# A change to a kernel

A Trainium2 kernel in raw Bass. Each change is traced through the code before it is run; then its result is given, and at the end why.

## The inputs

From the reference program:

~~~python
kernel_name = 'mk_seq_preln_d1_jaxref_r4_f6ece6'
~~~

The reference program's inputs, by name, type and shape:

~~~text
L0_attn_x: float32 [2, 2048, 256]
L0_attn_W1q: float32 [256, 256]
L0_attn_b1q: float32 [256]
L0_attn_W2q: float32 [256, 256]
L0_attn_b2q: float32 [256]
L0_attn_W1k: float32 [256, 256]
L0_attn_b1k: float32 [256]
L0_attn_W2k: float32 [256, 256]
L0_attn_b2k: float32 [256]
L0_attn_W1v: float32 [256, 256]
L0_attn_b1v: float32 [256]
L0_attn_W2v: float32 [256, 256]
L0_attn_b2v: float32 [256]
L0_attn_ln_w: float32 [256]
L0_attn_ln_b: float32 [256]
L0_ffn_tile_sigs: float32 [8, 32]
L0_ffn_W: float32 [8, 256, 256]
L0_ffn_b: float32 [8, 256]
~~~

## The kernel

This version passes the check below. Parts that the changes do not touch are left out, as marked.

~~~python
from contextlib import ExitStack
import concourse.bass as bass
from concourse import mybir
F32 = mybir.dt.float32
F32R = mybir.dt.float32r
I32 = mybir.dt.int32
ALU = mybir.AluOpType
ACT = mybir.ActivationFunctionType
AX_X = mybir.AxisListType.X
P = 128
NB = 2
T = 2048
C = 256
KC = C // P
GT = 512
CH = GT // P
PER = T // GT
STEPS = NB * PER
LAST = STEPS - 1
NT = 8
# ... lines 21 to 23 left out
NJ = T // P
# ... lines 25 to 30 left out
AHEAD, AMID = 6, 9
CLASSES = PER
# ... lines 33 to 36 left out
Q, K, V = range(3)
SPLITS = PER * CH - 1
XR = 3
# ... lines 40 to 43 left out
def mk_seq_kernel(nc, x, w1, w2, bias_cols, rows3, sigs2, ffn_w, ffn_b, pe, out):
# ... lines 45 to 48 left out
    with ExitStack() as ctx:
        def sb(name, shape, dt=F32):
            return ctx.enter_context(nc.sbuf_tensor(name, shape, dt))
        def ps(name):
            return ctx.enter_context(nc.psum_tensor(name, [P, 512], F32))
        def sem(name):
            return ctx.enter_context(nc.semaphore(name))
# ... lines 56 to 60 left out
        b2c = b_cols[:, 3:5]
# ... lines 62 to 64 left out
        ident = sb("ident", [P, P])
        tril = sb("tril", [P, P])
        half = sb("half", [P, CH])
        eps = sb("eps", [P, CH])
        reads = ExitStack()
        xt = [reads.enter_context(nc.sbuf_tensor(f"xt{i}", [P, CH, C], F32)) for i in range(2)]
        reads.close()
        XB = 4
        xb_all = sb("xb", [P, XB, 2, C], F32R)
        xres = [sb(f"xres{i}", [P, CH, ROW]) for i in range(XR)]
        xn = sb("xn", [P, CH, C])
        st1 = sb("st1", [P, CH, 6])
        mv1 = sb("mv1", [P, CH, 2])
        ve1 = sb("ve1", [P, CH])
        rs1 = sb("rs1", [P, CH])
        nm1 = sb("nm1", [P, CH])
        sh1 = sb("sh1", [P, CH])
        h32 = sb("h32", [P, 6, GT])
# ... lines 83 to 90 stand in the diff
        scT = sb("scT", [P, 2, GT], F32R)
        state = sb("state", [P, 2, KC * C], F32R)
        cen = sb("cen", [P, CH, C])
        o_junk = sb("o_junk", [P, CH, C], mybir.dt.bfloat16)
        sq2 = sb("sq2", [P, CH])
        w_mean = sb("w_mean", [P, KC])
        b_mean = sb("b_mean", [P, 1])
        st2 = sb("st2", [P, CH, 6])
        mv2 = sb("mv2", [P, CH, 2])
        ve2 = sb("ve2", [P, CH])
        rs2 = sb("rs2", [P, CH])
        st3 = sb("st3", [P, CH, 6])
        mv3 = sb("mv3", [P, CH, 2])
        ve3 = sb("ve3", [P, CH])
        nm3 = sb("nm3", [P, CH])
        ring = [ps(f"ring{i}") for i in range(3)]
        sc_ps = ps("sc_ps")
# ... lines 108 to 133 left out
        xnT_lo = sem("xnT_lo")
        gelu = sem("gelu")
        h_hi = sem("h_hi")
        h_lo_dve = sem("h_lo_dve")
        q_hi = sem("q_hi")
        q_lo = sem("q_lo")
        eye_set = sem("eye_set")
        k_hi = sem("k_hi")
        k_lo = sem("k_lo")
        v_sum = sem("v_sum")
        v_hi = sem("v_hi")
        v_lo = sem("v_lo")
        ktok_hi = sem("ktok_hi")
# ... lines 147 to 152 stand in the diff
        s_ready = sem("s_ready")
        s_hi = sem("s_hi")
        s_lo = sem("s_lo")
        o_stat = sem("o_stat")
        o_aggr = sem("o_aggr")
        o_cen = sem("o_cen")
        o_sq = sem("o_sq")
        w_even = sem("w_even")
        b_even = sem("b_even")
        var2 = sem("var2")
        rstd2 = sem("rstd2")
        x1_made = sem("x1_made")
        stat3 = sem("stat3")
# ... lines 166 to 197 left out
        wide = carve(2 * CLASSES * NT * NJ)
        chosen = wide.rearrange("p (a j t) -> p a j t", a=2 * CLASSES, t=NT)
# ... lines 200 to 224 left out
        hT = attention.enter_context(nc.sbuf_tensor("hT", [P, 6, 2, GT], F32R))
        peT = hT[0:2 * DP, 0:2].rearrange("p m a n -> p (m a n)")
        attention.close()
        H_ROWS = 6 * GT // ROW
        T_ROWS = 12 * GT // ROW
# ... lines 230 to 240 left out
        def t_bank(n):
            return sc_ps if n < AHEAD else ring[1]
        def pair_t(m):
            return [ring[0], sc_ps, ring[1]][m % 3]
        Y_BANKS = 5
        def pair_y(m):
            return [ring[2], w_ps, o_ps[1], s_ps, o_ps[0]][m % Y_BANKS]
        def pair_xb(m, a):
            if m % XB < 2:
                return xnT[:, m % XB].rearrange("p k n -> p (k n)")[:, a * GT:a * GT + GT]
            return xb_all[:, m % XB * 2 - 4:m % XB * 2 - 2].rearrange("p r a n -> p (r a n)")[:, a * GT:a * GT + GT]
        def pair_rows(m):
            i = (AMID + 2 * m) % ALL_ROWS
            if i + 2 <= H_ROWS:
                return in_h32[:, i * ROW:i * ROW + 2 * ROW].rearrange("p (b d) -> p b d", b=2)
            if i >= H_ROWS and i + 2 <= ALL_ROWS:
# ... lines 257 to 266 stand in the diff
        last_o = [o_ps[0], o_ps[1], s_ps, o_ps[0]]
        def dense_rows(e):
            return xres[LAST % XR][:, CH - DENSE + e, :]
        rconst = sem("rconst")
        tiles_in = sem("tiles_in")
        rv = sem("rv")
        rp = sem("rp")
        tile_less = sem("tile_less")
        tile_set = sem("tile_set")
        ones_set = sem("ones_set")
        wf_t = sem("wf_t")
        wf_hi = sem("wf_hi")
        wf_lo = sem("wf_lo")
# ... lines 280 to 294 left out
        def cols(c):
            return slice(c * P, (c + 1) * P)
# ... lines 297 to 308 left out
        def _(sp):
# ... lines 310 to 319 left out
            for i, w in enumerate((w1[Q], w1[K], w1[V], w2[Q], w2[K], w2[V])):
# ... lines 321 to 370 left out
        def _(te):
            def mm3(o, lhs, rhs, start=True, stop=True, check=False):
                n = len(lhs)
                for k in range(n):
                    for i, (a, c) in enumerate(SPLIT):
                        last = te.matmul(o, lhs[k][a], rhs[k][c], start=start and k == 0 and i == 0,
                                         stop=stop and k == n - 1 and i == 2, skip_group_check=check)
                return last
            def wpair(m, k, n0, n1):
                return [w_sp[:, m, a, k, n0:n1] for a in range(2)]
            def front_transposes(s, first):
# ... lines 382 to 384 left out
                for k in range(KC):
                    for c in range(CH):
                        last = te.transpose(ring[k][:, cols(c)], xn[:, c, cols(k)], ident[:, :])
                    last.then_inc(fill, 1)
            tiles = []
            def tile_number():
                n = len(tiles)
                if n < SLOTS:
                    if n == 0:
                        te.wait_ge(tiles_in, 16)
                    tiles.append(te.value_load(tile_i[0:1, n:n + 1], min_val=0, max_val=(NT - 1) * C))
            def bank_free(s, m):
                te.wait_ge(h_lo_dve, PARTS * s + m + 1)
            def front_h(s, ms, first):
                for m in ms:
                    if 4 <= s < 8:
                        tile_number()
                        tile_number()
# ... lines 403 to 409 stand in the diff
                        if m == 0:
                            te.wait_ge(xnT_lo, 2 * s + 1 + k)
                        last = mm3(ring[(2 + m) % 3][:, :], [wpair(m // 2, k, m % 2 * P, m % 2 * P + P)],
                                   [[xnT[:, a, k, :] for a in range(2)]], start=k == 0, stop=k == KC - 1)
                    last.then_inc(fill, 1)
            def rests_made(s, which):
                te.wait_ge(h_lo_dve, PARTS * s + 2 * which + 2)
            def front_qk(s, which, first):
                rests_made(s, which)
                if first:
                    te.wait_ge(w_lo, 4 + which)
                for j in (2 * which, 2 * which + 1):
                    if j < 3:
# ... lines 423 to 425 left out
                    mm3(ring[(8 + j) % 3][:, :], [wpair(3 + which, k, j % 2 * P, j % 2 * P + P) for k in range(KC)],
                        [[hT[:, 2 * which + k, a, :] for a in range(2)] for k in range(KC)]).then_inc(fill, 1)
            def front_v(s, first):
                rests_made(s, 2)
                if first:
                    te.wait_ge(w_lo, 6)
                for j in range(2):
                    if j == 0:
                        te.wait_ge(q_lo, 2 * s + 2)
                    else:
                        te.wait_ge(k_lo, 2 * s + 1)
                    for c in (2 * j, 2 * j + 1):
                        last = mm3(ring[j][:, c % 2 * C:c % 2 * C + C],
                                   [[hT[:, 4 + k, a, cols(c)] for a in range(2)] for k in range(KC)],
                                   [wpair(5, k, 0, C) for k in range(KC)])
                    last.then_inc(fill, 1)
            def front_scores(s):
# ... lines 443 to 463 stand in the diff
                back_scores(s, c)
            def back_state(s, c):
                i = CH * s + c
                if i >= 2:
                    te.wait_ge(o_sq, i - 1)
                o = o_ps[c % 2][:, 0:C]
                seen = has_state(s, c)
                if seen:
                    te.wait_ge(s_lo, splits_before(s, c))
                    mm3(o, [q_chunk(k, c) for k in range(KC)],
                        [[state[:, a, k * C:k * C + C] for a in range(2)] for k in range(KC)], stop=False)
                if c == 0:
                    te.wait_ge(v_lo, 2 * s + 2)
# ... lines 477 to 479 left out
                if state_kept(s, c):
                    te.wait_ge(ktok_lo, CH * s + c + 1)
                    for k in range(KC):
                        last = mm3(s_ps[:, k * C:k * C + C], [[ktok[:, a, c, cols(k)] for a in range(2)]], [vs],
                                   start=False, check=True)
                    last.then_inc(s_ready, 1)
            def back_scores(s, c):
                if c == 0:
                    te.wait_ge(sc_lo, s + 1)
                mm3(o_ps[c % 2][:, 0:C], [[scT[:, a, cols(c)] for a in range(2)]],
                    [[vtok[:, a, c, :] for a in range(2)]], start=not has_state(s, c)).then_inc(o_ready, 1)
            def tile_weights(t):
# ... lines 492 to 494 left out
                for k in range(KC):
                    for o in range(KC):
                        last = te.transpose(w_ps[:, k * C + o * P:k * C + o * P + P],
                                            tile_stage[t % 2][:, o, cols(k)], ident[:, :])
                last.then_inc(wf_t, 1)
            def route_scores():
                te.wait_ge(rv, SIGNED)
                te.wait_ge(table_in, 16)
                for j in range(NJ):
                    last = te.matmul(sc_ps[:, j * NT:j * NT + NT], peT[:, cols(j)], sgn_r[:, :],
                                     start=True, stop=True)
                last.then_inc(rp, 1)
# ... lines 507 to 513 left out
            for i in range(WARM):
                te.transpose(ring[2][:, 0:P], ident[:, :], ident[:, :])
            front_transposes(0, True)
            route_scores()
            front_h(0, range(6), True)
# ... lines 519 to 524 left out
            def dense_products(e, g):
# ... lines 526 to 531 left out
                mm3(pair_y(PAIRS + i)[:, :], [[pair_xb(PAIRS, a)[:, cols(2 * e + k)] for a in range(2)] for k in range(KC)],
                    [[wf[:, a, k, 2 * g * C:2 * g * C + 2 * C] for a in range(2)] for k in range(KC)]
                    ).then_inc(dense_ps, 1)
            def last_scores(j):
# ... lines 536 to 542 left out
                last = mm3(sc_bank[j].rearrange("p (c n) -> p c n", n=P),
                           [[kT[:, a, k, cols(j)] for a in range(2)] for k in range(KC)],
                           [q_from(k, j) for k in range(KC)])
                if j != 2:
                    last.then_inc(scores, 1)
# ... lines 548 to 557 left out
            def last_out(c):
# ... lines 559 to 566 left out
                pairs.append([scT[:, a, cols(c)] for a in range(2)])
                mm3(last_o[c][:, 0:C], pairs, [[vtok[:, a, j, :] for a in range(2)] for j in range(c + 1)], start=False
                    ).then_inc(o_ready, 1)
            def slot_transposes(n):
# ... lines 571 to 579 left out
                for k in range(KC):
                    last = te.transpose(t_bank(n)[:, cols(k)], xn[:, n % CH, cols(k)], ident[:, :])
                last.then_inc(xb_t, 1)
            def slot_products(n):
# ... lines 584 to 588 left out
                mm3(w_ps[:, 0:C], [[xb_all[:, n % XB, a, cols(k)] for a in range(2)] for k in range(KC)],
                    [[wf[:, a, k, bass.ds(tiles[n], C)] for a in range(2)] for k in range(KC)]).then_inc(y_ps, 1)
            def pair_transposes(m):
# ... lines 592 to 599 left out
                for i in range(4):
                    last = te.transpose(pair_t(m)[:, cols(i)], xn[:, (AMID + 2 * m + i // 2) % CH, cols(i % 2)], ident[:, :])
                last.then_inc(xb_t, 1)
            def pair_products(m):
# ... lines 604 to 606 left out
                    te.wait_ge(diagonal, CH - 1)
                elif m == 1:
                    te.wait_ge(y_done, AMID)
                elif m < Y_BANKS:
                    te.wait_ge(o_cen, CH * STEPS)
                else:
                    te.wait_ge(y_done, AMID + m - Y_BANKS + 1)
                for h in range(2):
                    t = tiles[AMID + 2 * m + h]
                    last = mm3(pair_y(m)[:, h * C:h * C + C],
                               [[pair_xb(m, a)[:, cols(2 * h + k)] for a in range(2)] for k in range(KC)],
                               [[wf[:, a, k, bass.ds(t, C)] for a in range(2)] for k in range(KC)])
                last.then_inc(y_ps, 1)
# ... lines 620 to 628 stand in the diff
                    tile_weights(3)
                elif s > 3:
                    tile_weights(s + 1)
                else:
                    tile_weights(s)
                back_chunk(s, 2)
                front_h(s + 1, (4, 5), False)
                if s == 3:
                    tile_weights(4)
                back_chunk(s, 3)
                front_qk(s + 1, 0, False)
                front_qk(s + 1, 1, False)
                front_v(s + 1, False)
# ... lines 642 to 645 left out
            front_h(LAST, (0,), False)
            tile_weights(NT - 1)
            back_scores(s, 0)
            front_h(LAST, (1,), False)
            slot_transposes(0)
            back_chunk(s, 1)
            front_h(LAST, (2, 3), False)
# ... lines 653 to 655 left out
            front_h(LAST, (4,), False)
            slot_products(1)
            slot_transposes(2)
            front_h(LAST, (5,), False)
# ... lines 660 to 698 left out
        def _(act):
# ... lines 700 to 703 left out
            nc.scalar.activation(warm[:, :], half[:, 0:1], ACT.Gelu)
            def xnT_rounded(s):
                for k in range(KC):
                    act.wait_ge(fill, FILLS * s + 1 + k)
                    nc.scalar.copy(xnT[:, 0, k, :], ring[k][:, :]).then_inc(xnT_hi, 1)
            def hidden(s, m):
                act.wait_ge(fill, FILLS * s + 3 + m)
                full = ring[(2 + m) % 3][:, :]
                nc.scalar.activation(full, ring[(2 + m) % 3][:, :], ACT.Gelu,
                                     bias=b1c[:, m // 2, m % 2:m % 2 + 1]).then_inc(gelu, 1)
                act.wait_ge(gelu, 6 * s + m + 1)
                nc.scalar.copy(hT[:, m, 0, :], full).then_inc(h_hi, 1)
            def q_rounded(s, j):
# ... lines 717 to 723 stand in the diff
                act.wait_ge(fill, FILLS * s + 11 + j)
                nc.scalar.activation(kT[:, 0, j, :], ring[(10 + j) % 3][:, :], ACT.Identity,
                                     bias=b2c[:, K, j:j + 1]).then_inc(k_hi, 1)
            def v_rounded(s, j):
                act.wait_ge(v_sum, 2 * s + 1 + j)
# ... lines 729 to 741 stand in the diff
                    nc.scalar.copy(state[:, 0, :], s_ps[:, :]).then_inc(s_hi, 1)
            def out_squared(s, c):
                i = CH * s + c
                act.wait_ge(o_cen, i + 1)
                if s:
                    act.wait_ge(o_sq, i + 1 - CH)
                    act.wait_ge(var2, s)
                nc.scalar.activation(o_junk[:, c, :], o_ps[c % 2][:, 0:C], ACT.Square, accum_out=sq2[:, c:c + 1]
                                     ).then_inc(o_sq, 1)
            def lead_norm(s, cs):
                if cs[0] == 0:
                    act.wait_ge(shift1, s + 1)
                    act.wait_ge(fill, FILLS * (s - 1) + 2)
                for c in cs:
                    last = nc.scalar.activation(xn[:, c, :], xt[s % 2][:, c, :], ACT.Identity, bias=sh1[:, c:c + 1],
                                                scale=rs1[:, c:c + 1])
                if cs[-1] == CH - 1:
                    last.then_inc(xn_done, 1)
            def tile_rounded(t):
                act.wait_ge(wf_t, t + 1)
                nc.scalar.copy(wf[:, 0, :, t * C:t * C + C], w_ps[:, :].rearrange("p (k n) -> p k n", k=KC)
                               ).then_inc(wf_hi, 1)
            def weights_rounded(i):
# ... lines 765 to 769 left out
                nc.scalar.copy(w_sp[:, i, 0, :, :], w_stage[:, i, :, :]).then_inc(w_hi, 1)
# ... lines 771 to 781 left out
            act.dma_start(sorted_rows.rearrange("(n p) d -> p n d", p=P),
                          blank[:, :].unsqueeze(1).broadcast_to([P, SLOTS, ROW])).then_inc(blank_in, 16)
# ... lines 784 to 813 left out
            def pair_rounded(m):
# ... lines 815 to 821 left out
                nc.scalar.copy(pair_xb(m, 0), pair_t(m)[:, :]).then_inc(xb_hi, 1)
            def slot_rounded(n):
# ... lines 824 to 828 left out
                nc.scalar.copy(xb_all[:, n % XB, 0, :], t_bank(n)[:, 0:C]).then_inc(xb_hi, 1)
            def last_rounded(j):
                act.wait_ge(diagonal, j + 1)
                w = (CH - 1 - j) * P
                nc.scalar.copy(sc_off[:, 0, off_at[j]:off_at[j] + w], sc_bank[j][:, P:P + w]).then_inc(off_hi, 1)
# ... lines 834 to 926 left out
        def _(dve):
# ... lines 928 to 931 left out
            def lead_var(s):
# ... lines 933 to 936 left out
                for c in range(CH):
                    last = nc.vector.bn_aggr(mv1[:, c, :], st1[:, c, :])
                last.then_inc(aggr1, 1)
            def lead_norm():
                dve.wait_ge(rstd1, 1)
                for c in range(CH):
                    last = nc.vector.tensor_scalar(xn[:, c, :], xt[0][:, c, :], mv1[:, c, 0:1], rs1[:, c:c + 1],
                                                   ALU.subtract, ALU.mult)
                last.then_inc(xn_done, 1)
            def xnT_rest(s):
                for k in range(KC):
                    dve.wait_ge(xnT_hi, 2 * s + 1 + k)
                    nc.vector.tensor_tensor(xnT[:, 1, k, :], ring[k][:, :], xnT[:, 0, k, :].bitcast(F32),
                                            ALU.subtract).then_inc(xnT_lo, 1)
            def h_rest(s, m):
                dve.wait_ge(h_hi, 6 * s + m + 1)
                nc.vector.tensor_tensor(hT[:, m, 1, :], ring[(2 + m) % 3][:, :], hT[:, m, 0, :].bitcast(F32),
                                        ALU.subtract).then_inc(h_lo_dve, 1)
# ... lines 955 to 962 stand in the diff
                nc.vector.scalar_tensor_tensor(out=kT[:, 1, j, :], in0=ring[(10 + j) % 3][:, :],
# ... lines 964 to 973 stand in the diff
                                        b2v_row[:, :].unsqueeze(1).broadcast_to([P, 2, C]),
                                        ALU.add).then_inc(v_sum, 1)
            def scores_rest(s):
                dve.wait_ge(sc_hi, s + 1)
                nc.vector.tensor_tensor(scT[:, 1, :], sc32[:, :], scT[:, 0, :].bitcast(F32),
                                        ALU.subtract).then_inc(sc_lo, 1)
            def state_cleared():
                nc.vector.memset(s_ps[:, :], 0.0).then_inc(zeroed, 1)
            def state_rest(s, c):
                if state_kept(s, c):
                    dve.wait_ge(s_hi, splits_before(s, c) + 1)
                    nc.vector.tensor_tensor(state[:, 1, :], s_ps[:, :], state[:, 0, :].bitcast(F32),
                                            ALU.subtract).then_inc(s_lo, 1)
# ... lines 987 to 989 left out
            def out_centred(s, c):
                i = CH * s + c
                o = (last_o[c] if s == LAST else o_ps[c % 2])[:, 0:C]
                dve.wait_ge(o_ready, i + 1)
                if s < LAST:
                    nc.vector.tensor_tensor(cen[:, c, :], o, lnw_row[:, :], ALU.mult).then_inc(o_cen, 1)
                    return
                nc.vector.bn_stats(st2[:, c, :], o).then_inc(o_stat, 1)
                dve.wait_ge(o_stat, c + 1)
                alone(dve, gate_dve)
                nc.vector.bn_aggr(mv2[:, c, :], st2[:, c, :]).then_inc(o_aggr, 1)
                dve.wait_ge(o_aggr, c + 1)
                nc.vector.scalar_tensor_tensor(out=cen[:, c, :], in0=o, scalar=mv2[:, c, 0:1], in1=lnw_row[:, :],
                                               op0=ALU.subtract, op1=ALU.mult).then_inc(o_cen, 1)
            def x1_final(s, cs):
# ... lines 1005 to 1008 left out
                for c in cs:
                    nc.vector.scalar_tensor_tensor(out=xres[s % XR][:, c, 0:C], in0=cen[:, c, :],
                                                   scalar=rs2[:, c:c + 1], in1=xres[s % XR][:, c, 0:C],
                                                   op0=ALU.mult, op1=ALU.add).then_inc(x1_made, 1)
            def x1_stats(s, cs):
                dve.wait_ge(x1_made, CH * s + cs[-1] + 1)
                for c in cs:
                    last = nc.vector.bn_stats(st3[:, c, :], xres[s % XR][:, c, 0:C])
                last.then_inc(stat3, 1)
            def x1_var(s, cs):
                part = s + 1 + (s == LAST) * (cs[0] // 2)
                these = slice(cs[0], cs[-1] + 1)
# ... lines 1021 to 1024 left out
                for c in cs:
                    last = nc.vector.bn_aggr(mv3[:, c, :], st3[:, c, :])
                last.then_inc(aggr3, 1)
                if s == LAST:
                    dve.wait_ge(aggr3, part)
                    nc.vector.tensor_scalar(nm3[:, these], mv3[:, these, 0], -1.0, None, ALU.mult)
                    nc.vector.tensor_scalar(ve3[:, these], mv3[:, these, 1], EPS, None, ALU.add).then_inc(var3, 1)
# ... lines 1032 to 1040 left out
            def over_t(a):
                return a.unsqueeze(1).broadcast_to([P, NT, NJ])
            def over_j(a):
                return a.unsqueeze(2).broadcast_to([P, NT, NJ])
# ... lines 1045 to 1051 left out
            def route_argmax():
# ... lines 1053 to 1057 left out
                link(nc.vector.tensor_tensor(rcand[:, :, :], req[:, :, :], revt[:, :, :], ALU.mult))
# ... lines 1059 to 1063 left out
            def route_blocks():
                link(nc.vector.tensor_tensor_scan(incl[:, :, :].rearrange("p t j -> p (t j)"),
                                                  keep[:, :, :].rearrange("p t j -> p (t j)"),
                                                  ranks[:, 1].rearrange("p t j -> p (t j)"), 0.0,
                                                  ALU.mult, ALU.add))
                link(nc.vector.tensor_tensor(held[:, :, :], incl[:, :, CH - 1:NJ:CH],
                                             incl[:, :, NJ - 1:NJ].broadcast_to([P, NT, CLASSES]), ALU.add))
                link(nc.vector.tensor_tensor(held[:, :, CLASSES - 1], incl[:, :, NJ - 1 - DENSE], incl[:, :, NJ - 1],
                                             ALU.add))
                link(nc.vector.tensor_scalar(held[:, :, CLASSES - 1], held[:, :, CLASSES - 1], float(P - 1), None, ALU.add))
                link(nc.vector.tensor_scalar(held[:, :, :], held[:, :, :], 1.0 / P, -BELOW, ALU.mult, ALU.add))
                link(nc.vector.tensor_scalar(held[:, :, :], held[:, :, :], NEAREST, None, ALU.add))
                link(nc.vector.tensor_scalar(sizes[:, 1:1 + CLASSES, :].rearrange("p c t -> p t c"), held[:, :, :],
                                             -NEAREST, float(P), ALU.add, ALU.mult))
            def route_order():
                full = sizes[:, 1:1 + CLASSES, :]
                link(nc.vector.tensor_tensor(rows_in[:, :, :], full, sizes[:, 0:CLASSES, :], ALU.subtract))
                link(nc.vector.tensor_tensor_scan(ends[:, :, :].rearrange("p c t -> p (c t)"), keep_all[:, :],
                                                  rows_in[:, :, :].rearrange("p c t -> p (c t)"), 0.0,
                                                  ALU.mult, ALU.add))
# ... lines 1084 to 1087 left out
                link(nc.vector.tensor_tensor(lesser[:, :, :], incl[:, :, :], ranks[:, 0], ALU.add))
                link(nc.vector.tensor_tensor(req[:, :, :], lesser[:, :, :], onehot[:, :, :], ALU.mult))
                link(nc.vector.tensor_reduce(mine[:, 2 * CLASSES, :], by_j(req[:, :, :]), AX_X, ALU.add))
            def route_chosen():
                link(nc.vector.tensor_tensor(
                    chosen[:, :, :, :],
                    sizes[:, 1:1 + 2 * CLASSES, :].unsqueeze(2).broadcast_to([P, 2 * CLASSES, NJ, NT]),
                    by_j(onehot[:, :, :]).unsqueeze(1).broadcast_to([P, 2 * CLASSES, NJ, NT]), ALU.mult))
                link(nc.vector.tensor_reduce(mine[:, 0:2 * CLASSES, :], chosen[:, :, :, :], AX_X, ALU.add))
            def route_slots():
                over_shape = [P, CLASSES - 1, NB, NJ]
                def per_class(i):
                    return mine[:, i:i + CLASSES - 1, :].unsqueeze(2).broadcast_to(over_shape)
                place = mine[:, 2 * CLASSES:2 * CLASSES + NB, :]
                link(nc.vector.tensor_tensor(mine[:, 2 * CLASSES + 1, :], mine[:, 2 * CLASSES, :],
                                             mine[:, CLASSES - 1, :], ALU.add))
                link(nc.vector.tensor_tensor(slot[:, :, :], place,
                                             mine[:, CLASSES:CLASSES + 1, :].broadcast_to([P, NB, NJ]), ALU.add))
                link(nc.vector.tensor_tensor(over[:, :, :, :], place.unsqueeze(1).broadcast_to(over_shape),
                                             per_class(0), ALU.is_ge))
                link(nc.vector.tensor_tensor(over[:, :, :, :], over[:, :, :, :], per_class(CLASSES + 1), ALU.mult))
                link(nc.vector.tensor_reduce(added[:, :, :], over[:, :, :, :].rearrange("p c b j -> p b j c"),
                                             AX_X, ALU.add))
                link(nc.vector.tensor_tensor(slot[:, :, :], slot[:, :, :], added[:, :, :], ALU.add))
                link(nc.vector.tensor_copy(slot_i[:, :, :], slot[:, :, :]))
                assert done[0] == SLOTTED, done
            def route_tables():
                link(nc.vector.tensor_scalar(past[:, :], ends[:, :, :].rearrange("p c t -> p (c t)"), row_no[:, 0:1], None,
                                             ALU.is_le))
                link(nc.vector.tensor_reduce(passed[:, :], past[:, :], AX_X, ALU.add))
                link(nc.vector.tensor_scalar(classes[:, :], passed[:, :], 1.0 / NT, -BELOW, ALU.mult, ALU.add))
                link(nc.vector.tensor_scalar(classes[:, :], classes[:, :], NEAREST, None, ALU.add))
                link(nc.vector.tensor_scalar(classes[:, :], classes[:, :], -NEAREST, float(-NT * C), ALU.add, ALU.mult))
                link(nc.vector.scalar_tensor_tensor(out=passed[:, :], in0=passed[:, :], scalar=float(C),
                                                    in1=classes[:, :], op0=ALU.mult, op1=ALU.add))
# ... lines 1123 to 1138 left out
            nc.vector.tensor_scalar(w_stage[:, 3, :, :], w_stage[:, 3, :, :], INV_SCALE, None,
                                    ALU.mult).then_inc(w_scaled, 1)
            weights_rest((3, 4))
            dve.wait_ge(w_in[5], 16)
            nc.vector.tensor_reduce(w_mean[:, :], w_stage[:, 5, :, :], AX_X, ALU.add).then_inc(w_even, 1)
            dve.wait_ge(w_even, 1)
            nc.vector.tensor_scalar(w_mean[:, :], w_mean[:, :], -1.0 / C, None, ALU.mult).then_inc(w_even, 1)
            dve.wait_ge(w_even, 2)
            nc.vector.tensor_tensor(w_stage[:, 5, :, :], w_stage[:, 5, :, :],
                                    w_mean[:, :].unsqueeze(2).broadcast_to([P, KC, C]), ALU.add).then_inc(w_even, 1)
            dve.wait_ge(small_in, 32)
            nc.vector.tensor_scalar(b2c[:, Q, :], b2c[:, Q, :], INV_SCALE, None, ALU.mult).then_inc(w_scaled, 1)
# ... lines 1151 to 1161 left out
            route_argmax()
            q_rest(0, (1,))
            k_rest(0, 0)
            nc.vector.tensor_reduce(b_mean[:, :], b2v_row[:, :], AX_X, ALU.add).then_inc(b_even, 1)
            dve.wait_ge(b_even, 1)
            nc.vector.tensor_scalar(b_mean[:, :], b_mean[:, :], -1.0 / C, None, ALU.mult).then_inc(b_even, 1)
            dve.wait_ge(b_even, 2)
            nc.vector.tensor_scalar(b2v_row[:, :], b2v_row[:, :], b_mean[:, 0:1], None, ALU.add).then_inc(b_even, 1)
            k_rest(0, 1)
            dve.wait_ge(b_even, 3)
            route_ranks()
            v_biased(0, 0)
            v_biased(0, 1)
# ... lines 1175 to 1184 stand in the diff
                                        xb_all[:, n % XB, 0, :].bitcast(F32), ALU.subtract).then_inc(xb_lo, 1)
            def slot_out(n):
                dve.wait_ge(y_ps, n + 1)
                r = row_buf(n)[:, 0:C]
                nc.vector.tensor_tensor(r, w_ps[:, 0:C], r, ALU.add).then_inc(y_done, 1)
            def pair_rest(m):
                dve.wait_ge(xb_hi, AMID + m + 1)
                nc.vector.tensor_tensor(pair_xb(m, 1), pair_t(m)[:, :], pair_xb(m, 0).bitcast(F32),
                                        ALU.subtract).then_inc(xb_lo, 1)
            def pair_out(m):
                dve.wait_ge(y_ps, AMID + m + 1)
                y = pair_y(m)[:, :].rearrange("p (b c) -> p b c", b=2)
                r = pair_rows(m)
                if r is not None:
                    last = nc.vector.tensor_tensor(r[:, :, 0:C], y, r[:, :, 0:C], ALU.add)
                else:
                    for h in range(2):
                        r = row_buf(AMID + 2 * m + h)[:, 0:C]
                        last = nc.vector.tensor_tensor(r, y[:, h, :], r, ALU.add)
                last.then_inc(y_done, 1)
            def dense_out(e, t):
# ... lines 1206 to 1210 left out
                nc.vector.scalar_tensor_tensor(out=dense_rows(e)[:, 0:C], in0=pair_y(PAIRS + i)[:, t % 2 * C:t % 2 * C + C],
                                               scalar=onehot[:, t, j:j + 1], in1=dense_rows(e)[:, 0:C],
                                               op0=ALU.mult, op1=ALU.add).then_inc(dense_done, 1)
            def last_masked(j):
                dve.wait_ge(scores, CH * LAST + min(j, 2) + 1)
                made = nc.vector.tensor_tensor(sc32[:, cols(j)], sc_bank[j][:, 0:P], tril[:, :], ALU.mult)
                if j != 2:
                    made.then_inc(diagonal, 1)
            def last_v_rest(j):
                dve.wait_ge(v_hi, 2 * LAST + 1 + j)
                nc.vector.tensor_tensor(vtok[:, 1, 2 * j:2 * j + 2, :], v32[:, 2 * j:2 * j + 2, :],
                                        vtok[:, 0, 2 * j:2 * j + 2, :].bitcast(F32), ALU.subtract).then_inc(v_lo, 1)
            def last_rest(j):
                dve.wait_ge(off_hi, j + 1)
                at, w = off_at[j], (CH - 1 - j) * P
                nc.vector.tensor_tensor(sc_off[:, 1, at:at + w], sc_bank[j][:, P:P + w],
# ... lines 1227 to 1232 stand in the diff
                if s:
                    x1_var(s - 1, range(CH))
                state_rest(s, 1)
                out_centred(s, 1)
                if s == 0:
                    route_blocks()
                elif s == 1:
                    route_chosen()
                lead_stat(s + 2)
                h_rest(s + 1, 2)
                lead_var(s + 2)
                h_rest(s + 1, 3)
                state_rest(s, 2)
                out_centred(s, 2)
# ... lines 1247 to 1259 left out
                h_rest(s + 1, 5)
                out_centred(s, 3)
                if s == 3:
                    tile_rest(4)
                q_rest(s + 1, (0,))
                state_rest(s, 3)
                q_rest(s + 1, (1,))
                x1_final(s, (0,))
                k_rest(s + 1, 0)
                x1_final(s, (1,))
                k_rest(s + 1, 1)
                v_biased(s + 1, 0)
                x1_final(s, (2,))
# ... lines 1273 to 1286 stand in the diff
            h_rest(LAST, 1)
            x1_var(s - 1, range(CH))
            slot_rest(0)
            state_rest(s, 1)
            out_centred(s, 1)
            h_rest(LAST, 2)
            h_rest(LAST, 3)
            slot_out(0)
            slot_rest(1)
            state_rest(s, 2)
            out_centred(s, 2)
            h_rest(LAST, 4)
            slot_out(1)
            slot_rest(2)
            h_rest(LAST, 5)
            out_centred(s, 3)
# ... lines 1303 to 1331 left out
            out_centred(LAST, 0)
            out_centred(LAST, 1)
# ... lines 1334 to 1336 left out
            out_centred(LAST, 2)
# ... lines 1338 to 1340 left out
            out_centred(LAST, 3)
# ... lines 1342 to 1358 left out
        def _(pool):
            pool.dma_start(peT, pe).then_inc(table_in, 16)
            nc.gpsimd.memset(ident[:, :], 0.0).then_inc(consts, 1)
            pool.wait_ge(consts, 1)
            nc.gpsimd.affine_select(out=ident[:, :], in_=ident[:, :], compare_op=ALU.not_equal, fill=1.0, base=0,
# ... lines 1364 to 1368 left out
            nc.gpsimd.memset(tril[:, :], 1.0).then_inc(rconst, 1)
            pool.wait_ge(rconst, 1)
            exact = dict(allow_small_or_imprecise_dtypes=True)
            def rstd_lead(s):
                pool.wait_ge(aggr1, s + 1)
                nc.gpsimd.tensor_scalar(nm1[:, :], mv1[:, :, 0], -1.0, None, ALU.mult)
                nc.gpsimd.tensor_tensor(ve1[:, :], mv1[:, :, 1], eps[:, :], ALU.add).then_inc(var1, 1)
# ... lines 1376 to 1378 left out
                nc.gpsimd.tensor_tensor(sh1[:, :], nm1[:, :], rs1[:, :], ALU.mult).then_inc(shift1, 1)
            def residual(s):
# ... lines 1381 to 1383 left out
                nc.gpsimd.iota(xres[s % XR][:, :, PLACE].bitcast(I32), [[P, CH]], base=s * GT, channel_multiplier=1)
                nc.gpsimd.tensor_tensor(xres[s % XR][:, :, 0:C], xt[s % 2][:, :, :],
                                        lnb_row[:, :].unsqueeze(1).broadcast_to([P, CH, C]),
                                        ALU.add).then_inc(res_done, 1)
# ... lines 1388 to 1393 left out
            def rstd_out(s, cs=range(CH)):
                part, these = s + 1, slice(cs[0], cs[-1] + 1)
                if s < LAST:
                    pool.wait_ge(o_sq, CH * s + CH)
                    nc.gpsimd.tensor_scalar(ve2[:, :], sq2[:, :], 1.0 / C, EPS, ALU.mult, ALU.add).then_inc(var2, 1)
                else:
                    part = s + 1 + cs[0] // 2
                    pool.wait_ge(o_aggr, cs[-1] + 1)
                    nc.gpsimd.tensor_tensor(ve2[:, these], mv2[:, these, 1], eps[:, these], ALU.add).then_inc(var2, 1)
                pool.wait_ge(var2, part)
                nc.gpsimd.tensor_tensor(rs2[:, these], ve2[:, these], half[:, these], ALU.pow).then_inc(rstd2, 1)
            def rstd_x1(s, cs=range(CH)):
                part, these = s + 1 + (s == LAST) * (cs[0] // 2), slice(cs[0], cs[-1] + 1)
                if s < LAST:
                    pool.wait_ge(aggr3, part)
                    nc.gpsimd.tensor_scalar(nm3[:, :], mv3[:, :, 0], -1.0, None, ALU.mult)
                    nc.gpsimd.tensor_tensor(ve3[:, :], mv3[:, :, 1], eps[:, :], ALU.add).then_inc(var3, 1)
                pool.wait_ge(var3, part)
                nc.gpsimd.tensor_tensor(xres[s % XR][:, these, RSTD], ve3[:, these], half[:, these], ALU.pow
                                        ).then_inc(rstd3, 1)
                pool.wait_ge(rstd3, part)
                nc.gpsimd.tensor_tensor(xres[s % XR][:, these, SHIFT], nm3[:, these], xres[s % XR][:, these, RSTD],
                                        ALU.mult).then_inc(shift3, 1)
# ... lines 1417 to 1424 left out
            nc.gpsimd.affine_select(out=tril[:, :], in_=tril[:, :], compare_op=ALU.is_ge, fill=0.0, base=0,
                                    pattern=[[1, P]], channel_multiplier=-1).then_inc(consts, 1)
            nc.gpsimd.memset(ones[:, :], 1.0).then_inc(rconst, 1)
            nc.gpsimd.memset(lower[:, :], 0.0)
            nc.gpsimd.memset(keep_all[:, :], 1.0)
            nc.gpsimd.memset(sizes[:, 0, :], 0.0)
            nc.gpsimd.memset(shifts[:, 0, :], 0.0)
            nc.gpsimd.memset(keep[:, :, :], 1.0).then_inc(rconst, 1)
            pool.wait_ge(rconst, 3)
            nc.gpsimd.memset(keep[:, :, 0:1], 0.0).then_inc(rconst, 1)
            nc.gpsimd.affine_select(out=lower[:, :], in_=lower[:, :], compare_op=ALU.is_gt, fill=-1.0, base=0,
                                    pattern=[[1, P]], channel_multiplier=-1).then_inc(rconst, 1)
            nc.gpsimd.iota(revt[:, :, :], [[-1, NT], [0, NJ]], base=NT, channel_multiplier=0, **exact)
# ... lines 1438 to 1445 stand in the diff
            rstd_lead(1)
            v_rest(0)
            def tile_shifted(t):
                pool.wait_ge(tile_in[t % 2], 16 * (t // 2) + 16)
                w = tile_stage[t % 2]
                for o in range(KC):
                    nc.gpsimd.tensor_scalar(w[:, o, 0:C - 1], w[:, o, 0:C - 1], w[:, o, C - 1:C], None,
                                            ALU.subtract).then_inc(tile_less, 1)
                if t == 0:
                    pool.wait_ge(bias_in, 16)
                pool.wait_ge(tile_less, KC * t + KC)
                nc.gpsimd.tensor_copy(w[:, :, C - 1], bias_c[:, t, :]).then_inc(tile_set, 1)
            tile_shifted(0)
# ... lines 1459 to 1543 left out
~~~

## The check

Each version is built for the chip and then run in the instruction-level simulator with its race detector on. The run must end, and the outputs must be finite and agree with the reference within bounds. A version can fail by a data race, a semaphore race, a deadlock, NaN or inf, wrong values, a read of memory that it has not written, or a refusal by the build. The simulator fills memory that was never written with NaN and refuses most reads of bytes that still belong to an earlier tile.

## Change 1, to the kernel above

~~~diff
--- before.py
+++ after.py
@@ -83,8 +83,8 @@
         v32 = sb("v32", [P, CH, C])
         sc32 = sb("sc32", [P, GT])
         xnT = sb("xnT", [P, 2, KC, GT], F32R)
-        q_eye = sb("q_eye", [P, KC, CH, 2, P], F32R)
-        q_low = sb("q_low", [P, KC, CH, P], F32R)
+        q_all = sb("q_all", [P, KC, CH, 3, P], F32R)
+        sc_part = sb("sc_part", [P, GT])
         kT = sb("kT", [P, 2, KC, GT], F32R)
         ktok = sb("ktok", [P, 2, CH, C], F32R)
         vtok = sb("vtok", [P, 2, CH, C], F32R)
@@ -147,6 +147,8 @@
         ktok_lo = sem("ktok_lo")
         scores = sem("scores")
         sc_mask = sem("sc_mask")
+        sc_parted = sem("sc_parted")
+        sc_sum = sem("sc_sum")
         sc_hi = sem("sc_hi")
         sc_lo = sem("sc_lo")
         o_ready = sem("o_ready")
@@ -257,10 +259,13 @@
                 return in_hT[:, i - H_ROWS:i - H_ROWS + 2, :]
             return None
         kept = [sc_ps, w_ps, ring[2], sc_ps]
+        HI, LO, EYE = (1, 0), (2, 1), (0, 2)
         def q_chunk(k, c):
-            return [q_eye[:, k, c, 0, :], q_low[:, k, c, :]]
+            return [q_all[:, k, c, HI[k], :], q_all[:, k, c, LO[k], :]]
         def q_from(k, j):
-            return [q_eye[:, k, j:CH, 0, :], q_low[:, k, j:CH, :]]
+            return [q_all[:, k, j:CH, HI[k], :], q_all[:, k, j:CH, LO[k], :]]
+        def kept_k(c):
+            return kept[c][:, :].rearrange("p (a n) -> p a n", a=4)[:, 0:4:3, :]
         off_at = [0, 3 * P, 5 * P]
         sc_off = ktok[:, :, :, :].rearrange("p a c d -> p a (c d)")
         sc_bank = [sc_ps[:, 0:4 * P], ring[2][:, 0:3 * P], ring[0][:, 0:2 * P], ring[0][:, 2 * P:3 * P]]
@@ -403,7 +408,7 @@
                     if m >= 3:
                         bank_free(s, m - 3)
                     elif m == 0 and s:
-                        te.wait_ge(sc_mask, CH * s - 1)
+                        te.wait_ge(sc_sum, CH * s - 1)
                     if first and m % 2 == 0:
                         te.wait_ge(w_lo, m // 2 + 1)
                     for k in range(KC):
@@ -443,21 +448,20 @@
                 te.wait_ge(q_lo, 2 * s + 2)
                 te.wait_ge(k_lo, 2 * s + 2)
                 if s == 0:
-                    te.wait_ge(eye_set, 1)
+                    te.wait_ge(eye_set, 2)
                 else:
                     te.wait_ge(wf_lo, tiles_turned(s))
                 for c in range(CH):
                     if c == CH - 1:
-                        te.wait_ge(sc_mask, CH * s + 1)
-                    o = kept[c][:, 0:P]
-                    both = kept[c][:, :].rearrange("p (a n) -> p a n", a=2)
+                        te.wait_ge(sc_sum, CH * s + 1)
+                    bank = kept[c][:, :].rearrange("p (a n) -> p a n", a=4)
                     for k in range(KC):
-                        wide = both[:, :, 0:P] if k else kept[c][:, 0:2 * P].rearrange("p (a n) -> p a n", a=2)
                         k_hi_c, k_lo_c = [kT[:, a, k, cols(c)] for a in range(2)]
-                        te.matmul(wide, k_hi_c, q_eye[:, k, c], start=k == 0, stop=False, skip_group_check=True)
-                        te.matmul(o, k_hi_c, q_low[:, k, c, :], start=False, stop=False, skip_group_check=True)
-                        last = te.matmul(wide, k_lo_c, q_eye[:, k, c], start=False, stop=k == KC - 1,
-                                         skip_group_check=True)
+                        te.matmul(bank[:, k:k + 3, :], k_hi_c, q_all[:, k, c], start=k == 0, stop=False,
+                                  skip_group_check=True)
+                        these = bank[:, 1:4:2, :] if k else bank[:, 0:2, :]
+                        q_and_eye = q_all[:, k, c, 0:3:2, :] if k else q_all[:, k, c, 0:2, :]
+                        last = te.matmul(these, k_lo_c, q_and_eye, start=False, stop=k == KC - 1, skip_group_check=True)
                     last.then_inc(scores, 1)
             def back_chunk(s, c):
                 back_state(s, c)
@@ -620,9 +624,8 @@
             for s in range(LAST - 1):
                 front_transposes(s + 1, False)
                 back_state(s, 0)
-                front_h(s + 1, (0,), False)
+                front_h(s + 1, (0, 1), False)
                 back_scores(s, 0)
-                front_h(s + 1, (1,), False)
                 back_chunk(s, 1)
                 front_h(s + 1, (2, 3), False)
                 if s == 3:
@@ -717,7 +720,7 @@
                 if j == 0:
                     act.wait_ge(o_ready, CH * s)
                 act.wait_ge(fill, FILLS * s + 9 + j)
-                nc.scalar.activation(q_eye[:, j, :, 0, :], ring[(8 + j) % 3][:, :].rearrange("p (c n) -> p c n", c=CH),
+                nc.scalar.activation(q_all[:, j, :, HI[j], :], ring[(8 + j) % 3][:, :].rearrange("p (c n) -> p c n", c=CH),
                                      ACT.Identity,
                                      bias=b2c[:, Q, j:j + 1]).then_inc(q_hi, 1)
             def k_rounded(s, j):
@@ -729,13 +732,16 @@
                 nc.scalar.copy(vtok[:, 0, 2 * j:2 * j + 2, :], v32[:, 2 * j:2 * j + 2, :]).then_inc(v_hi, 1)
             def scores_rounded(s):
                 if s < LAST:
-                    act.wait_ge(sc_mask, CH * s + CH)
+                    act.wait_ge(sc_mask, s + 1)
                 else:
                     act.wait_ge(diagonal, CH - 1)
                 nc.scalar.copy(scT[:, 0, :], sc32[:, :]).then_inc(sc_hi, 1)
             def ktok_rounded(s, c):
                 act.wait_ge(scores, CH * s + c + 1)
-                nc.scalar.copy(ktok[:, 0, c, :], kept[c][:, P:P + C]).then_inc(ktok_hi, 1)
+                nc.scalar.copy(ktok[:, 0, c, :].rearrange("p (a n) -> p a n", a=2), kept_k(c)).then_inc(ktok_hi, 1)
+                if s and c == 0:
+                    act.wait_ge(sc_sum, CH * s)
+                nc.scalar.copy(sc_part[:, cols(c)], kept[c][:, 2 * P:3 * P]).then_inc(sc_parted, 1)
             def state_rounded(s, c):
                 if state_kept(s, c):
                     act.wait_ge(s_ready, splits_before(s, c) + 1)
@@ -955,8 +961,8 @@
             def q_rest(s, js=(0, 1)):
                 for j in js:
                     dve.wait_ge(q_hi, 2 * s + 1 + j)
-                    nc.vector.scalar_tensor_tensor(out=q_low[:, j], in0=ring[(8 + j) % 3][:, :].rearrange("p (c n) -> p c n", c=CH),
-                                                   scalar=b2c[:, Q, j:j + 1], in1=q_eye[:, j, :, 0, :].bitcast(F32),
+                    nc.vector.scalar_tensor_tensor(out=q_all[:, j, :, LO[j], :], in0=ring[(8 + j) % 3][:, :].rearrange("p (c n) -> p c n", c=CH),
+                                                   scalar=b2c[:, Q, j:j + 1], in1=q_all[:, j, :, HI[j], :].bitcast(F32),
                                                    op0=ALU.add, op1=ALU.subtract).then_inc(q_lo, 1)
             def k_rest(s, j):
                 dve.wait_ge(k_hi, 2 * s + 1 + j)
@@ -964,10 +970,17 @@
                                                scalar=b2c[:, K, j:j + 1], in1=kT[:, 0, j, :].bitcast(F32),
                                                op0=ALU.add, op1=ALU.subtract).then_inc(k_lo, 1)
             def chunk_rest(s, c):
-                dve.wait_ge(ktok_hi, CH * s + c + 1)
-                nc.vector.tensor_tensor(ktok[:, 1, c, :], kept[c][:, P:P + C], ktok[:, 0, c, :].bitcast(F32),
+                dve.wait_ge(sc_parted, CH * s + c + 1)
+                nc.vector.tensor_tensor(ktok[:, 1, c, :].rearrange("p (a n) -> p a n", a=2), kept_k(c),
+                                        ktok[:, 0, c, :].bitcast(F32).rearrange("p (a n) -> p a n", a=2),
                                         ALU.subtract).then_inc(ktok_lo, 1)
-                nc.vector.tensor_tensor(sc32[:, cols(c)], kept[c][:, 0:P], tril[:, :], ALU.mult).then_inc(sc_mask, 1)
+                nc.vector.tensor_tensor(sc32[:, cols(c)], kept[c][:, P:2 * P], sc_part[:, cols(c)],
+                                        ALU.add).then_inc(sc_sum, 1)
+            def scores_masked(s):
+                dve.wait_ge(sc_sum, CH * s + CH)
+                nc.vector.tensor_tensor(sc32[:, :].rearrange("p (c i) -> p c i", c=CH),
+                                        sc32[:, :].rearrange("p (c i) -> p c i", c=CH),
+                                        tril[:, :].unsqueeze(1).broadcast_to([P, CH, P]), ALU.mult).then_inc(sc_mask, 1)
             def v_biased(s, j):
                 dve.wait_ge(fill, FILLS * s + 13 + j)
                 nc.vector.tensor_tensor(v32[:, 2 * j:2 * j + 2, :], ring[j][:, :].rearrange("p (c d) -> p c d", c=2),
@@ -1175,10 +1188,10 @@
             dve.wait_ge(consts, 4)
             for c in range(CH):
                 chunk_rest(0, c)
+            scores_masked(0)
             xnT_rest(1)
             scores_rest(0)
             state_rest(0, 0)
-            out_centred(0, 0)
             def slot_rest(n):
                 dve.wait_ge(xb_hi, n + 1)
                 nc.vector.tensor_tensor(xb_all[:, n % XB, 1, :], t_bank(n)[:, 0:C],
@@ -1227,6 +1240,7 @@
                                         sc_off[:, 0, at:at + w].bitcast(F32), ALU.subtract).then_inc(off_lo, 1)
             for s in range(LAST - 1):
                 h_rest(s + 1, 0)
+                out_centred(s, 0)
                 if s:
                     x1_stats(s - 1, range(CH))
                 h_rest(s + 1, 1)
@@ -1273,14 +1287,15 @@
                 v_biased(s + 1, 1)
                 for c in range(CH):
                     chunk_rest(s + 1, c)
+                scores_masked(s + 1)
                 xnT_rest(s + 2)
                 scores_rest(s + 1)
                 state_rest(s + 1, 0)
                 x1_final(s, (3,))
-                out_centred(s + 1, 0)
             s = LAST - 1
             dve.wait_ge(fill, FILLS * LAST + 2)
             nc.vector.memset(xn[:, :, C - 1:C], 1.0).then_inc(ones_set, 1)
+            out_centred(s, 0)
             h_rest(LAST, 0)
             x1_stats(s - 1, range(CH))
             tile_rest(NT - 1)
@@ -1438,8 +1453,9 @@
             nc.gpsimd.iota(row_no[:, :], [[P, 1]], base=0, channel_multiplier=P, **exact).then_inc(rconst, 1)
             pool.wait_ge(small_in, 32)
             residual(0)
-            nc.gpsimd.tensor_copy(q_eye[:, :, :, 1, :].rearrange("p k c n -> p (k c) n"),
-                                  ident[:, :].unsqueeze(1).broadcast_to([P, KC * CH, P])).then_inc(eye_set, 1)
+            for k in range(KC):
+                nc.gpsimd.tensor_copy(q_all[:, k, :, EYE[k], :],
+                                      ident[:, :].unsqueeze(1).broadcast_to([P, CH, P])).then_inc(eye_set, 1)
             nc.gpsimd.memset(blank[:, :], 0.0).then_inc(blank_set, 1)
             pool.wait_ge(blank_set, 1)
             nc.gpsimd.memset(blank[:, PLACE:PLACE + 1].bitcast(I32), NOWHERE).then_inc(blank_set, 1)
~~~

### Trace

1. Hunks in order.
 - `q_eye` and `q_low` become `q_all [P, KC, CH, 3, P]`; `sc_part [P, GT]` is new.
 - Semaphores `sc_parted` and `sc_sum` are new.
 - `HI, LO, EYE` slots, `q_chunk`, `q_from` and `kept_k` are defined.
 - `front_h` at m=0 waits on `sc_sum`.
 - `front_scores` writes four 128-column blocks per `kept` bank with two matmuls per k, and waits `eye_set` 2 and `sc_sum`.
 - TensorE issues `front_h(s + 1, (0, 1))` before `back_scores(s, 0)`.
 - ScalarE: `q_rounded` target, `sc_mask` threshold s+1, and `ktok_rounded` gains a copy into `sc_part`.
 - VectorE: `q_rest` target, `chunk_rest` sums into `sc32`, new `scores_masked`, and `out_centred(s, 0)` moved behind `h_rest(s + 1, 0)`, with the last one before `h_rest(LAST, 0)`.
 - GpSimd writes the identity in two copies.

2. Layout of `q_all`. For k=0: slot 0 eye, 1 hi, 2 lo. For k=1: slot 0 hi, 1 lo, 2 eye. First matmul, k=0, goes to blocks 0..2: K half 0, hi·hi, hi·lo. For k=1, blocks 1..3: hi·hi added to block 1, hi·lo added to block 2, K half 1 in block 3. The `k_lo_c` matmul, k=0: blocks 0,1 take slots 0,1 (eye, hi). For k=1: blocks `1:4:2` = 1,3 take slots `0:3:2` = 0,2 (hi, eye). All pairs match, so block 1 plus block 2 holds the three products, and blocks 0 and 3 hold K whole. `kept_k` picks `0:4:3` = 0,3.

3. Is block 3 safe with `start=False`, never covered by the `start` matmul? The Trainium skill's PSUM page states that the first matmul clears the bits over the whole 2 KiB bank, so k=1 overwrites block 3 and its `k_lo_c` matmul then adds. Block 2 was covered at k=0, so it accumulates. Shapes are 384 and 256 columns, within 512. Every call carries `skip_group_check=True`, so block 2's absent stop is not a group complaint.

4. Do strided slices count right? `0:3:2`, `1:4:2` and `0:4:3` need rounding up to 2 elements. `incl[:, :, CH - 1:NJ:CH]` is 3:16:4 and must match CLASSES=4 in `held`, which holds only with rounding up.

5. PSUM readers of one bank. ScalarE reads blocks 0 and 3, then block 2 with `then_inc(sc_parted, 1)`. VectorE waits `sc_parted` 4s+c+1 before either read. ScalarE is FIFO and `sc_parted` sits on its later copy, so `ktok[:, 0, c]` is also made. Chunks 0 and 3 share `sc_ps`: TensorE at c=3 waits `sc_sum` 4s+1, the sum of chunk 0, VectorE's last read there. No collision remains.

6. Bank reuse. `ring[2]` is chunk 2; at step s `front_h` waits 4s-1 = 4(s-1)+3, exactly chunk 2's sum. At s=1 that is 3, at LAST=7 it is 27. `w_ps` is chunk 1: `tile_weights` in the loop comes after `back_scores(s, 0)`, whose `sc_lo` wait follows `scores_rest`, which follows all sums. The next step's `sc_ps` write waits `q_lo` and `k_lo`, incremented by VectorE after the previous sums. Block 3 of `ring[2]` held the k fill j=1; `k_lo` 2s+2 covers its last reader.

7. `sc_part` reuse. At s≥1, c=0 ScalarE waits `sc_sum` 4s, all sums of the prior step, before overwriting; c=1..3 follow it in the queue if the calls come in ascending c (the call lines are left out). Could that wait hang? VectorE's sums of step s-1 need only `sc_parted` of step s-1, issued earlier. It closes.

8. `sc32`. Sums write it, `scores_masked` waits `sc_sum` 4s+4, an explicit wait for the same-engine read after write. It increments `sc_mask` once, total s+1, matching `scores_rounded`. `scores_rest(s)` waits `sc_hi` and reads before the next step's sums overwrite; s=LAST uses `diagonal`. Calls cover steps 0 and s+1 for s=0..5, hence 0..6, equal to every step below LAST. `tril` is ready by `dve.wait_ge(consts, 4)` before the first chunk.

9. `q_all` writers. ScalarE writes hi, VectorE lo, GpSimd eye: disjoint slots. The new identity copies each increment `eye_set`, and TensorE waits 2, so both exist before the first read. Overwriting hi or lo next step follows `act.wait_ge(o_ready, CH * s)`, every product of the previous step; lo follows through `q_hi`. `q_from` keeps a legal step along the partition.

10. Operand legality. The sum reads one PSUM input (`kept[c]`) and one SBUF input (`sc_part`); the rest does likewise. The mask product is SBUF only. GpSimd touches SBUF only. `q_all` is 2*4*3*128*4 = 12288 bytes, equal to 8192+4096 before; `sc_part` adds 2048 bytes. The printed lines do not allow a full total.

11. Does the new order lock up? TensorE, s=0: `back_state(0, 0)`, `front_h(1, (0, 1))`, `back_scores(0, 0)`. m=0 needs `sc_sum` 3 and `xnT_lo`, m=1 uses `ring[0]`, already released by both `xnT_lo` waits. VectorE: `xnT_rest(1)`, `scores_rest(0)`, `state_rest(0, 0)`, `h_rest(1, 0)`, `out_centred(0, 0)`. `h_rest(1, 0)` needs `h_hi` from `hidden(1, 0)`, which needs the fill issued before `back_scores`. No visible cycle. `h_rest(1, 1)` comes after `out_centred`, and `front_h` m=3 needs `h_lo_dve` for m=0 only, m=4 for m=1.

12. Could ScalarE issue `out_squared(s, 0)` before `hidden(s + 1, 0)`? Then `o_cen` would wait for `h_rest`, which would wait for `hidden`, a cycle. That call order is left out, and the diff does not move it. TensorE already issued the m=0 fill before the scores product, which fits `hidden` first. This stays the main exposure.

13. Last iteration, s=LAST-1=6: `out_centred(6, 0)` precedes `h_rest(7, 0)`; TensorE's `back_scores(6, 0)` follows `front_h(7, (0,))` and `tile_weights(NT - 1)`, neither needing `h_rest(7, 0)` in printed lines. The old order also had this call ahead of `h_rest(7, 0)`. `cen[:, 0]` was read by `x1_final(5, (0,))` earlier on VectorE.

14. Left-out waits on `sc_mask` would now see smaller totals; no printed one is stale. The riskiest new access is the read of PSUM blocks 2 and 1 by two engines, closed by `dve.wait_ge(sc_parted, CH * s + c + 1)`. No fault follows from the printed lines, so the forecast is a pass, with a hang through hidden call order as the residual risk.

Verdict before the run: it passes the check (chance of passing: 83 in 100).

### Result

The version passed the check. It also gave the right result on a Trainium2 chip.

## Why change 1 passed

A near version failed with a data race:

~~~text
PsumBankConflict: PSUM bank conflict (core 0): DVE READ(sc_ps) and the earlier Activation READ(sc_ps) both use PSUM bank 3, partitions 0-31, and nothing orders them: the earlier instruction is Activation instruction #36 and engine DVE is only synchronized with Activation instructions through #35.
Prior Instruction I-3575 : ACT TensorCopy out=[dt.float32@sc_part_set:[[512, 128], [1, 128]]] in=[dt.float32@sc_ps_set+256:[[512, 128], [1, 128]]]  update:S[sc_parted]++1
[cut]
~~~

From that version to this one:

~~~diff
--- before.py
+++ after.py
@@ -971,9 +971,8 @@
                                                op0=ALU.add, op1=ALU.subtract).then_inc(k_lo, 1)
             def chunk_rest(s, c):
-                dve.wait_ge(ktok_hi, CH * s + c + 1)
+                dve.wait_ge(sc_parted, CH * s + c + 1)
                 nc.vector.tensor_tensor(ktok[:, 1, c, :].rearrange("p (a n) -> p a n", a=2), kept_k(c),
                                         ktok[:, 0, c, :].bitcast(F32).rearrange("p (a n) -> p a n", a=2),
                                         ALU.subtract).then_inc(ktok_lo, 1)
-                dve.wait_ge(sc_parted, CH * s + c + 1)
                 nc.vector.tensor_tensor(sc32[:, cols(c)], kept[c][:, P:2 * P], sc_part[:, cols(c)],
                                         ALU.add).then_inc(sc_sum, 1)
~~~

The easiest place to break is one `kept` bank read by two engines. `ktok_rounded` has ScalarE copy blocks 0 and 3 (`kept_k(c)`), then block 2 (`kept[c][:, 2 * P:3 * P]`). Only the second copy carries `then_inc(sc_parted, 1)`. VectorE then reads blocks 0 and 3, and afterwards block 1.

The near version let the first VectorE read go at `dve.wait_ge(ktok_hi, CH * s + c + 1)`, which covers only the first ScalarE copy, and waited for `sc_parted` just before the sum. Its message names I-3575, the copy from `sc_ps_set+256` (block 2) that updates `sc_parted`, against a DVE READ of `sc_ps`. That read is likely the `ktok` subtraction. DVE was synchronized only through Activation #35, while the copy is #36.

The columns differ, but the bank and the partitions are the same. The message counts read against read as a conflict. The Trainium skill's PSUM page says the same of ScalarE and VectorE on one bank and quadrant, and measured it on trn2.

Here `dve.wait_ge(sc_parted, CH * s + c + 1)` stands before both VectorE reads. ScalarE's queue is FIFO, so `ktok[:, 0, c, :]` is also complete by then. At c=3, which reuses `sc_ps`, TensorE waits for `sc_sum` at `CH * s + 1`, incremented by chunk 0's sum, the last read of that bank.

The trace in hindsight. The forecast was right. Step 5 decided it, with "VectorE waits `sc_parted` 4s+c+1 before either read". Step 14 is false in naming the riskiest access as "the read of PSUM blocks 2 and 1". The near version already had the `sc_parted` wait before the block 1 read, and the exposed pair was likely VectorE's read of blocks 0 and 3 against ScalarE's read of block 2. The line it cites as closing the risk is the right one. Steps 7 and 12 rested on ScalarE's call order in left-out lines, and step 14 left open possible unseen waits on `sc_mask`. The completed runs settle the hang doubt for this version. Step 10 left the space total unformed, and the build settles it.

To carry over. When one engine gains one more read of a PSUM bank that another engine accesses after it on the same partitions, check that the other engine's wait covers the last of those reads before the first of those accesses, even where both only read and the columns differ.
